# A change to a kernel

A Trainium2 kernel in raw Bass. Each change is traced through the code before it is run; then its result is given, and at the end why.

## The inputs

From the reference program:

~~~python
kernel_name = 'mk_xattn_ffn_d1_seqx_r8_b61e9e'
~~~

The reference program's inputs, by name, type and shape:

~~~text
x: float32 [64, 128, 128]
ctx_1024: float32 [64, 120, 128]
L0_xattn_wq: float32 [128, 128]
L0_xattn_bq: float32 [128]
L0_xattn_wk: float32 [128, 128]
L0_xattn_bk: float32 [128]
L0_xattn_wv: float32 [128, 128]
L0_xattn_bv: float32 [128]
L0_xattn_wo: float32 [128, 128]
L0_xattn_bo: float32 [128]
L0_ffn_gate_w: float32 [8, 128]
L0_ffn_expert_bias: float32 [8]
L0_ffn_w1: float32 [8, 128, 352]
L0_ffn_w2: float32 [8, 352, 128]
L0_ffn_w3: float32 [8, 128, 352]
~~~

## The kernel

This version passes the check below. Parts that the changes do not touch are left out, as marked.

~~~python
from collections import namedtuple
from contextlib import ExitStack
import concourse.bass as bass
from concourse import mybir
F32 = mybir.dt.float32
F32R = mybir.dt.float32r
BF16 = mybir.dt.bfloat16
I32 = mybir.dt.int32
U32 = mybir.dt.uint32
ALU = mybir.AluOpType
ACT = mybir.ActivationFunctionType
AX = mybir.AxisListType
P = 128
HEADS = 16
EPS = 1e-5
def due(n):
    return not isinstance(n, int) or n > 0
def at(step, i, count, first=0):
    if first <= i < count:
        step(i)
def build(nc, x, ctx_in, wqT, bq, wkT, bk, wvT, bv, woT, bo, gateT, ebias, w1, w2, w3, out):
    B, S, D = x.shape
    K = ctx_in.shape[1]
    DH = D // HEADS
    E, _, HID = w1.shape
    T = B * S
    SCALE = float(DH) ** -0.5
    QUADS, PAIRS, HALVES = B // 4, B // 2, 2 * B
    HC = (HID + P - 1) // P
    CHUNK = [min(P, HID - c * P) for c in range(HC)]
    EARLY = QUADS * 3 // 4
    UPTO = EARLY, QUADS - 2, QUADS - 1, QUADS
    LOTS = len(UPTO)
    CAP = T + P
    NT = 2 * T // P + E - 1
    NT0 = -(-(2 * 4 * S * EARLY - E * (P - 1)) // P)
    NT_UPTO = [2 * 4 * S * n // P + E - 1 for n in UPTO]
    NT_EARLY = NT_UPTO[0]
    assert NT0 <= P and NT - NT0 <= P
    HIDDEN_ACT = NT_EARLY + 6
    def sum_round(n):
        if n < EARLY:
            return NT_EARLY + 9 + n * 3 // 2
        return NT_UPTO[1] + 11 + 2 * (n - EARLY) if n < QUADS - 2 else NT_UPTO[2] + 8
    def summed_in(r):
        return [n for n in range(QUADS - 1) if sum_round(n) == r]
    SPARE = (E - 1) * P
    ROW = D + 1
    NOWHERE = 4 * T
    VW = 32
# ... lines 51 to 57 stand in the diff
        def sb(name, shape, dt=F32):
            return stack.enter_context(nc.sbuf_tensor(name, shape, dt))
        def ps(name, shape, dt=F32):
            return stack.enter_context(nc.psum_tensor(name, shape, dt))
        names = iter(range(10 ** 6))
        def sem(name):
            return stack.enter_context(nc.semaphore(name))
        wq_s, wk_s, wv_s, wo_s = (sb(n, [P, D]) for n in ("wq_s", "wk_s", "wv_s", "wo_s"))
        gate_s = sb("gate_s", [P, E])
        bq_s, bk_s, bqs_s = sb("bq_s", [P, 1]), sb("bk_s", [P, 1]), sb("bqs_s", [P, 1])
        bv_s, bo_b, bo_sum, eb_b = sb("bv_s", [P, 1]), sb("bo_b", [P, D]), sb("bo_sum", [P, D]), sb("eb_b", [P, E])
        w1_h, w1_l = sb("w1_h", [P, E * HID], F32R), sb("w1_l", [P, E * HID], F32R)
        w3_h, w3_l = sb("w3_h", [P, E * HID], F32R), sb("w3_l", [P, E * HID], F32R)
        w2_s = sb("w2_s", [P, HC, E * D])
        w_in = sb("w_in", [P, 2, HID])
        ident = sb("ident", [P, P])
        before = sb("before", [P, P], BF16)
        ones = sb("ones", [P, P], BF16)
        iota_e = sb("iota_e", [P, E])
        minus_half, unread = sb("minus_half", [P, 1]), sb("unread", [P, 1])
        place_of = sb("place_of", [P, B, 2], I32)
        padding = sb("padding", [P, ROW])
        x_s, c_s = sb("x_s", [P, 3, 2 * D]), sb("c_s", [P, 3, 2 * D])
        x2 = sb("x2", [P, B, D])
# ... lines 82 to 85 left out
        xn, xcT = sb("xn", [P, 4, D]), sb("xcT", [P, 2 * P + 2 * K])
        wq_p, wk_p = sb("wq_p", [P, D]), sb("wk_p", [P, D])
        qk = sb("qk", [P, 2, 4 * P + 4 * K], F32R)
        QH, QL, KH, KL = slice(0, 2 * P), slice(2 * P, 4 * P), slice(4 * P, 4 * P + 2 * K), slice(4 * P + 2 * K, 4 * P + 4 * K)
        qs, ks = sb("qs", [P, 3, 4, 2, 2, P], F32R), sb("ks", [P, 3, 4, 2 * K], F32R)
# ... lines 91 to 94 left out
        rden, on, onT = sb("rden", [P, 16, 2]), sb("on", [P, 2, D]), sb("onT", [P, 2 * P])
# ... lines 96 to 103 left out
        rows = sb("rows", [P, 4, 2, ROW])
# ... lines 105 to 114 left out
        tile_col = sb("tile_col", [P, 2, 2], I32)
        ends = sb("ends", [1, E], I32)
        t_exp, t_row = sb("t_exp", [1, 8 + (NT + 3) // 4 * 4], I32), sb("t_row", [1, NT], I32)
        NX = 12
        old_q = qs[:, :, :, :, :, :].rearrange("p r s e b q -> p r (s e b q)").bitcast(F32)
        xs = old_q[:, 2, 0:NX * ROW].rearrange("p (q r) -> p q r", q=NX)
        xsT_h, xsT_l = (qk[:, n, 0:4 * P].rearrange("p (q t) -> p q t", q=4) for n in range(2))
        free = 0
        act = v1[:, free:free + 2 * HID].rearrange("p (h n) -> p h n", h=2)
        free += 2 * HID
        hid = v1[:, free:free + 3 * HID].rearrange("p (h n) -> p h n", h=3)
        free += 3 * HID
        hidT = v1[:, free:free + 2 * HC * P].rearrange("p (h c t) -> p h c t", h=2, c=HC)
        free += 2 * HC * P
        y_s = v1[:, free:free + 4 * D].rearrange("p (q d) -> p q d", q=4)
        LG, YB = 4, 4
        both = old_q[:, 0:2, :].rearrange("p r n -> p (r n)").rearrange("p (y g k d) -> p y g k d", y=YB, g=LG, k=2)
        score_b, turned_b = ps("score_b", [P, 2, 512]), ps("turned_b", [P, 2, 512])
        u_b, m_a, m_b, m_c = (ps(n, [P, 512]) for n in ("u_b", "m_a", "m_b", "m_c"))
        h1_b, h3_b = (score_b[:, 0, :], turned_b[:, 0, :]), (score_b[:, 1, :], turned_b[:, 1, :])
        hT_b, y_b = m_a, u_b
        def xT_b(t):
            return m_a[:, t * P:t * P + P] if t < 2 else u_b[:, (t - 2) * P:(t - 1) * P] if t < 4 else m_c[:, 0:P]
        def turned_in_round(r):
# ... lines 139 to 145 stand in the diff
        ATTENTION = ("stats1 var1 eps1 mean1 rstd1 shift1 xn xbo T T_e qk qh ql kh kl v v_e S max mT nm_e ST exp PV "
                     "U back rden on onT onT_e O x2 stats2 var2 eps2 mean2 rstd2 shift2 xn2 xn2T xn2T_e logits "
                     "lmax lsub ex esum rsum prb biased top topi chosen gate_w gates pos row_of place_w places "
# ... lines 149 to 155 stand in the diff
        counted, table_out = sem("counted"), sem("table_out")
        EXPERTS = "xT xT_h xT_l h act hid hT hT_e y y_e".split()
        f = namedtuple("Experts", EXPERTS)(*[sem("f_" + n) for n in EXPERTS])
        tile_in = [sem(f"tile_in{n}") for n in range(NX)]
        tile_out = [sem(f"tile_out{n}") for n in range(4)]
# ... lines 161 to 169 stand in the diff
            return (w1, w1_h[:, cols], w1_l[:, cols], e) if n % 2 == 0 else (w3, w3_h[:, cols], w3_l[:, cols], e)
        def tile(step, t):
            if 0 <= t < NT:
                step(t, t % 4)
        def three_passes(eng, out, lhs, rhs, **where):
            (lh, ll), (rh, rl) = lhs, rhs
            eng.matmul(out, lh, rh, start=True, stop=False, **where)
            eng.matmul(out, lh, rl, start=False, stop=False, **where)
            return eng.matmul(out, ll, rh, start=False, stop=True, **where)
        def settled(eng):
            eng.nop(nofuse=True)
        @block.sync
        def _(eng):
            def load_x(p):
                if due(2 * p - 4): eng.wait_ge(c.xn, 2 * p - 4)
                if due(p - 2): eng.wait_ge(c.xbo, p - 2)
                eng.dma_start(x_s[:, p % 3, :].rearrange("p (b d) -> p b d", b=2),
                              x[2 * p:2 * p + 2, :, :].rearrange("b s d -> s b d")).then_inc(x_in[p % 3], 16)
            def load_c(p):
# ... lines 189 to 217 stand in the diff
                for a in range(2):
                    row = 64 * a + 63
                    eng.dma_start(qs[row:row + 1, p % 3, :, :, :, :].rearrange("p s e b q -> p (s e b) q").bitcast(F32),
                                  nm_s[HEADS * a:HEADS * a + HEADS, p % 2, :].bitcast(F32)).then_inc(nm_in, 16)
            def load_piece(n):
                whole, _, _, e = piece(n)
                if due(n - 1): eng.wait_ge(weights_l, n - 1)
                eng.dma_start(w_in[:, n % 2, :], whole[e, :, :]).then_inc(piece_in[n % 2], 16)
            load_x(0)
            load_c(0)
            for dst, src in ((wq_s, wqT), (wk_s, wkT), (wv_s, wvT)):
                eng.dma_start(dst[:, :], src).then_inc(weights, 16)
            def later(n):
                if 2 <= n < 2 + HC:
                    h = n - 2
                    eng.dma_start(
                        w2_s[0:CHUNK[h], h, :].rearrange("p (e n) -> p e n", e=E),
                        w2[:, h * P:h * P + CHUNK[h], :].rearrange("e p n -> p e n")).then_inc(ffn_weights, 16)
                if 5 <= n < 5 + E - 1:
                    if n == 5:
                        eng.wait_ge(pad_rows, 2)
                    r = E * CAP + (n - 5) * P
                    eng.dma_start(xs_dram[r:r + P, :], padding[:, :]).then_inc(spare_r, 16)
            end_rows = [eng.alloc_register(f"end_row{e}") for e in range(E)]
# ... lines 242 to 253 left out
            def read_table(i):
                n, first = (NT0, NT - NT0)[i], NT0 * i
                eng.wait_ge(table_out, 32 * (i + 1))
                for k, dst in enumerate((t_row[0:1, first:first + n], t_exp[0:1, 4 + first:4 + first + n])):
                    eng.dma_start(dst, table_dram[i, k:k + 1, 0:n]).then_inc(table, 16)
            def tiles_ready(i):
                for u in range(4):
                    eng.wait_ge(scat[u], 32 * (EARLY, QUADS)[i])
                if i == 1:
                    eng.wait_ge(padded, 16 * E)
                    eng.wait_ge(spare_r, 16 * (E - 1))
                eng.wait_ge(table, 32 * (i + 1))
            def tile_load(t, q):
                if t == 0: eng.wait_ge(c.ST, HALVES - 8)
                if due(t - NX + 1):
                    eng.wait_ge(f.xT, t - NX + 1)
                    eng.wait_ge(tile_out[q], ((t - NX) // 4 + 1) * 16)
                row = eng.value_load(t_row[0:1, t:t + 1], min_val=0, max_val=E * CAP + SPARE - P)
                eng.dma_start(xs[:, t % NX, :], xs_dram[bass.ds(row, P), :]).then_inc(tile_in[t % NX], 16)
            def results_there(n):
                for q in range(4):
                    eng.wait_ge(tile_out[q], 16 * ((n - q + 3) // 4))
            def y_load(n):
                q = n % YB
                if n < YB: eng.wait_ge(c.ST, HALVES)
                if due(n - YB + 1): eng.wait_ge(total, n - YB + 1)
# ... lines 280 to 300 stand in the diff
            for t in range(NT):
                if t == NT0 - 30:
                    write_table(1)
                if t == NT0 - 26:
                    read_table(1)
                if t == NT0 - 20:
                    pad_ends()
                if t == NT0:
                    tiles_ready(1)
                tile(tile_load, t)
                for n in summed_in(t - 1):
                    if n in UPTO or n == 0:
                        results_there(NT_UPTO[UPTO.index(n) + 1 if n else 0])
                    y_load(n)
            for n in range(QUADS):
                if n == QUADS - 1 or sum_round(n) >= NT - 1:
                    if n in UPTO:
                        results_there(NT_UPTO[UPTO.index(n) + 1])
                    y_load(n)
        @block.gpsimd
        def _(eng):
            made = [0]
            def const(ins):
# ... lines 324 to 331 left out
            const(eng.memset(ks[:, :, :, :].bitcast(F32), 1.0))
            assert made[0] == N_FIRST
            def other_consts():
# ... lines 335 to 344 left out
                for dst in (row_of[:, 1, 4, :], region[:, :]):
                    const(eng.iota(dst, [[CAP, E]], base=0, channel_multiplier=0, allow_small_or_imprecise_dtypes=True))
# ... lines 347 to 350 left out
                assert made[0] == N_CONSTS
                eng.memset(padding[:, 0:D], 0.0).then_inc(pad_rows, 1)
                eng.memset(padding[:, D:ROW].bitcast(I32), NOWHERE).then_inc(pad_rows, 1)
            def clear_values(p):
# ... lines 355 to 358 left out
                eng.memset(part.rearrange("p (n w) -> p n w", w=VW)[:, :, DH:DH + 1], 1.0).then_inc(cleared_v, 1)
            def rstd(m, var, used, eps, mean, rstd_, shift, mv, ve, mn, rs, sh):
                def run(n):
# ... lines 362 to 366 left out
                    eng.tensor_scalar(mn[:, h, :], mv[:, h, :, 0], -1.0, None, ALU.mult).then_inc(mean, 1)
# ... lines 368 to 373 left out
                    eng.tensor_tensor(sh[:, h, :], mn[:, h, :], rs[:, h, :], ALU.mult).then_inc(shift, 1)
                return run
            def keep_input(p):
                if p == 0:
                    eng.wait_ge(bo_ready, 1)
# ... lines 379 to 382 left out
            def gated_row(b, k):
# ... lines 384 to 389 left out
                eng.tensor_tensor(rows[:, u, k, 0:D], xn2[:, n % 2, u, :],
                                  gates[:, n % 2, u, k:k + 1].broadcast_to((P, D)), ALU.mult).then_inc(c.rows, 1)
            def placed_row(b, k):
                eng.tensor_copy(rows[:, b % 4, k, D:ROW].bitcast(I32), place_of[:, b, k:k + 1]).then_inc(c.placed, 1)
            def send(b, k):
# ... lines 395 to 397 left out
                eng.wait_ge(c.rows, 2 * b + k + 1)
                eng.wait_ge(c.placed, 2 * b + k + 1)
                settled(eng)
                eng.indirect_dma_start(
                    xs_dram, bass.IndirectOffsetOnAxis(ap=places[:, n % 2, u, k:k + 1], axis=0),
                    rows[:, u, k, :], None).then_inc(scat[u], 16)
# ... lines 404 to 452 left out
                if placed < sends: space()
                if r == 5:
                    rstd2(QUADS - 1)
                if r % 4 == 0 and placed < sends:
                    send_alone(first + placed // 2, placed % 2)
                    space()
                    placed += 1
        @block.vector
        def _(eng):
            def clear_queries(p):
                eng.memset(qs[:, p, :, :, :, :].bitcast(F32), 0.0).then_inc(cleared_q, 1)
            def stats1(b):
                p, u = b // 2, b % 2
                eng.wait_ge(x_in[p % 3], 16 * (p // 3 + 1))
                if due(b - 3): eng.wait_ge(c.var1, b - 3)
                settled(eng)
                eng.bn_stats(st1[:, b % 4, :], x_s[:, p % 3, u * D:u * D + D]).then_inc(c.stats1, 1)
            def var1(b):
                p, u = b // 2, b % 2
                eng.wait_ge(c.stats1, b + 1)
                if due(p - 1): eng.wait_ge(c.shift1, p - 1)
                settled(eng)
                eng.bn_aggr(mv1[:, p % 2, u, :], st1[:, b % 4, :]).then_inc(c.var1, 1)
# ... lines 476 to 488 stand in the diff
                p, u, h = g // 4, g // 2 % 2, g % 2
                eng.wait_ge(c.S, g + 1)
                if due(p - 1): eng.wait_ge(c.mT, p - 1)
                eng.tensor_reduce(nm[:, p % 2, :].rearrange("p (a h n u) -> p a h n u", a=2, h=2, u=2)[:, :, h, :, u],
                                  score_b[:, :, 0:4 * K].rearrange("p a (n k) -> p a n k", k=K),
                                  AX.X, ALU.max, negate=True).then_inc(c.max, 1)
            o_all = m_b[:, :].rearrange("p (t w) -> p t w", w=VW)
            def denominators(m):
                eng.wait_ge(c.back, m + 1)
                if due(m): eng.wait_ge(c.on, m)
                eng.reciprocal(rden[:, :, :], o_all[:, :, DH:2 * DH + 2:DH + 1]).then_inc(c.rden, 1)
            def divide(m):
                eng.wait_ge(c.rden, m + 1)
                if due(m): eng.wait_ge(c.onT, m)
                eng.tensor_tensor(on[:, :, :].rearrange("p b (t j d) -> p (b t) j d", j=2, d=DH),
                                  o_all[:, :, 0:2 * DH + 2].rearrange("p t (j e) -> p t j e", j=2)[:, :, :, 0:DH],
                                  rden[:, :, :].unsqueeze(3).broadcast_to((P, 16, 2, DH)), ALU.mult).then_inc(c.on, 1)
            def residual(m):
                eng.wait_ge(c.O, m + 1)
                eng.wait_ge(c.xbo, m + 1)
                two = x2[:, 2 * m:2 * m + 2, :].rearrange("p b d -> p (b d)")
                eng.tensor_tensor(two, m_c[:, 0:2 * D], two, ALU.add).then_inc(c.x2, 1)
            def stats2(b):
# ... lines 512 to 540 left out
            def probabilities(n):
                eng.wait_ge(c.rsum, n + 1)
                if due(n): eng.wait_ge(c.gate_w, n)
                eng.tensor_tensor(prb[:, :, :], ex[:, :, :], over_e(rsum[:, :]), ALU.mult).then_inc(c.prb, 1)
# ... lines 545 to 559 left out
            def one_hot(n):
                if n == 0: eng.wait_ge(consts, N_CONSTS)
# ... lines 562 to 568 left out
            def gate_parts(n):
                eng.wait_ge(c.chosen, n + 1)
                if due(n): eng.wait_ge(c.gates, n)
                eng.tensor_tensor(gate_w[:, :, :, :], chosen[:, n % 2, 0:4, :, :],
                                  prb[:, :, :].unsqueeze(2).broadcast_to((P, 4, 2, E)), ALU.mult).then_inc(c.gate_w, 1)
            def gate_sums(n):
                eng.wait_ge(c.gate_w, n + 1)
                if due(4 * n - 4): eng.wait_ge(c.rows, 8 * n - 8)
# ... lines 577 to 586 left out
            def place_parts(n):
# ... lines 588 to 590 left out
                eng.tensor_tensor(place_w[:, :, :, :], chosen[:, h, 0:4, :, :],
                                  row_of[:, h, 0:4, :].unsqueeze(2).broadcast_to((P, 4, 2, E)),
                                  ALU.mult).then_inc(c.place_w, 1)
# ... lines 594 to 608 left out
            def sums(out, parts):
                link(eng.tensor_reduce(out, parts, AX.X, ALU.add))
# ... lines 611 to 616 left out
            def first_counts():
# ... lines 618 to 620 left out
                link(eng.tensor_scalar(full[:, 0, :], ntile[:, 0, :], float(P), None, ALU.mult))
                link(eng.tensor_scalar(jump[:, 0:E], full[:, 0, :], -1.0, float(CAP), ALU.mult, ALU.add))
                link(eng.tensor_tensor(part[:, 0, :, :], upto_e[:, :, :],
                                       full[:, 0, :].unsqueeze(1).broadcast_to((P, E, E)), ALU.mult))
                sums(upto[:, 0, :], part[:, 0, :, :])
            def skipped(lots):
# ... lines 627 to 629 left out
                link(eng.tensor_tensor(skips[:, 0:n], passes[:, 0:n], jump[:, 0:n], ALU.mult))
# ... lines 631 to 641 left out
            def lots_of_rows():
# ... lines 643 to 646 left out
                link(eng.tensor_scalar(full[:, :, :], ntile[:, :, :], float(P), None, ALU.mult))
                link(eng.tensor_tensor(bound[:, 1:LOTS + 1, :], full[:, :, :],
                                       region[:, :].unsqueeze(1).broadcast_to(each), ALU.add))
            def lots_skips():
                starts = bound[:, :, :].rearrange("p l e -> p (l e)")
                n = LOTS * E
                link(eng.tensor_tensor(length[:, :, :], bound[:, 1:LOTS + 1, :], bound[:, 0:LOTS, :], ALU.subtract))
                link(eng.tensor_tensor(jump[:, 0:n - 1], starts[:, 1:n], starts[:, E:n + E - 1], ALU.subtract))
                link(eng.tensor_scalar(jump[:, n - 1:n], starts[:, n + E - 1:n + E], -1.0, float(E * CAP),
                                       ALU.mult, ALU.add))
            def lots_sums():
                each = (P, LOTS, E, E)
                link(eng.tensor_tensor(part[:, :, :, :], upto_e[:, :, :].unsqueeze(1).broadcast_to(each),
                                       length[:, :, :].unsqueeze(2).broadcast_to(each), ALU.mult))
                sums(upto[:, :, :], part[:, :, :, :])
            def lots_in_turn():
                for l in range(1, LOTS):
                    link(eng.tensor_tensor(upto[:, l, :], upto[:, l, :], upto[:, l - 1, E - 1:E].broadcast_to((P, E)),
                                           ALU.add))
            def second_rows():
                link(eng.tensor_tensor(skip[:, :], skip[:, :], bound[:, 0, 0:1], ALU.add))
                eng.tensor_tensor(tile_col[:, 1, 0:1], trow[:, :], skip[:, :], ALU.add).then_inc(counted, 1)
                link(eng.tensor_copy(whole_p[:, :], passed[:, :]))
                eng.tensor_scalar(tile_col[:, 1, 1:2], whole_p[:, :], E - 1, None, ALU.bitwise_and).then_inc(counted, 1)
            def bias_sum():
                eng.wait_ge(bo_p, 1)
                eng.tensor_tensor(bo_sum[:, :], bo_b[:, :], m_c[:, 0:D], ALU.add).then_inc(bo_ready, 1)
            for b in range(2):
                stats1(b)
# ... lines 676 to 685 stand in the diff
            for n in range(-6, QUADS - 1):
                if n == -3: bias_sum()
                at(var2, 4 * n - 4, B)
                at(logit_max, n - 2, QUADS)
                at(var2, 4 * n - 3, B)
                at(logit_shift, n - 2, QUADS)
                at(low_q, 2 * n + 4, PAIRS, 1)
                at(maxima, 8 * n + 10, HALVES)
                at(ex_sum, n - 2, QUADS)
                at(low_k, 2 * n + 4, PAIRS, 1)
                at(clear_queries, 2 * n + 5, 3)
                at(share, n - 2, QUADS)
                at(residual, 2 * n - 1, PAIRS)
                at(maxima, 8 * n + 11, HALVES)
                at(probabilities, n - 2, QUADS)
                at(var1, 4 * n + 14, B, 2)
                at(stats2, 4 * n - 2, B)
                at(bias, n - 2, QUADS)
                at(denominators, 2 * n, PAIRS)
                at(best, 4 * n - 8, B)
                at(stats2, 4 * n - 1, B)
                at(best, 4 * n - 7, B)
                at(best_index, 4 * n - 8, B)
                at(best, 4 * n - 6, B)
# ... lines 710 to 736 left out
                if n == -3:
                    low_q(0)
                    low_k(0)
                at(stats1, 4 * n + 18, B, 2)
                at(divide, 2 * n + 1, PAIRS)
                at(maxima, 8 * n + 16, HALVES)
                at(residual, 2 * n, PAIRS)
                at(low_part, n + 1, QUADS)
                at(stats2, 4 * n, B)
                at(stats2, 4 * n + 1, B)
                at(maxima, 8 * n + 17, HALVES)
                if n == EARLY + 1:
                    first_counts()
                    first_rows()
            def gated(t, q):
                h = q % 2
                eng.wait_ge(f.act, t + 1)
                if due(t - 2): eng.wait_ge(f.hT, t - 2)
                eng.tensor_tensor(hid[:, t % 3, :], h3_b[h][:, 0:HID], act[:, h, :], ALU.mult).then_inc(f.hid, 1)
            def hidden(t, q):
                h = q % 2
                eng.wait_ge(f.hT, t + 1)
                if due(t - 1): eng.wait_ge(f.y, t - 1)
                eng.tensor_copy(hidT[:, h, :, :],
# ... lines 761 to 767 stand in the diff
                q, whole = n % YB, x2[:, n * LG:n * LG + LG, :]
                eng.wait_ge(y_in[q], (n - q) * 4 + 16)
                eng.tensor_tensor(whole, whole, both[:, q, :, 0, :], ALU.add).then_inc(added, 1)
                eng.wait_ge(added, n + 1)
                eng.tensor_tensor(whole, whole, both[:, q, :, 1, :], ALU.add).then_inc(total, 1)
            def last_quads(r):
                if r == 2:
                    stats2(B - 4)
                    stats2(B - 3)
                if r == 3:
                    stats2(B - 2)
                    stats2(B - 1)
                if r == 4:
                    for b in range(B - 4, B):
                        var2(b)
                for n, first in ((QUADS - 2, 6), (QUADS - 1, 26)):
                    if r == first:
                        logit_max(n)
                        logit_shift(n)
                    if r == first + 2:
                        ex_sum(n)
                        share(n)
                    if r == first + 3:
# ... lines 791 to 843 left out
            best_index(4 * k + 2)
            best_index(4 * k + 3)
            one_hot(k)
            gate_parts(k)
            for r in range(NT + 3):
                if r == 3: residual(2 * n + 1)
                if r == 4: tile(tokens_low, 5)
                if r - 2 < HIDDEN_ACT: tile(hidden, r - 2)
                tile(gated, r)
                if r == 1:
                    residual(2 * n)
                    rank(k)
                for t in turned_in_round(r):
                    if t != 5: tile(tokens_low, t)
                if r == 1:
                    denominators(2 * n + 1)
                    divide(2 * n + 1)
                    place_parts(k)
                    gate_sums(k)
                    place_sums(k)
                last_quads(r)
                for n in summed_in(r):
                    add_up(n)
# ... lines 867 to 876 stand in the diff
            eng.dma_start(bv_s[:, :], bv.rearrange("(p a) -> p a", a=1)).then_inc(late_weights, 16)
            eng.dma_start(gate_s[:, :], gateT).then_inc(late_weights, 16)
            for dst, src in ((bo_b, bo), (eb_b, ebias)):
                n = src.shape[0]
                eng.dma_start(dst[:, :], src.rearrange("(a n) -> a n", a=1).broadcast_to((P, n))).then_inc(late_weights, 16)
            def normalise1(b):
                p, u = b // 2, b % 2
                eng.wait_ge(c.shift1, p + 1)
                if due(p - 1): eng.wait_ge(c.T, p - 1)
                eng.activation(xn[:, b % 4, :], x_s[:, p % 3, u * D:u * D + D], ACT.Identity,
                               bias=sh1[:, p % 2, u:u + 1], scale=rs1[:, p % 2, u:u + 1]).then_inc(c.xn, 1)
            def inputs(p):
                eng.wait_ge(c.T, p + 1)
                if due(p): eng.wait_ge(c.v, p)
                eng.activation(xcT[:, :], m_a[:, 0:2 * P + 2 * K], ACT.Copy).then_inc(c.T_e, 1)
# ... lines 892 to 902 stand in the diff
                part = 2 * HEADS * VW
                eng.wait_ge(c.v, p + 1)
                eng.wait_ge(cleared_v, min(2 * p + 2, 8))
                if due(4 * p - 12): eng.wait_ge(c.PV, 4 * p - 12)
                eng.activation(
                    v1[0:K, p % 4 * part:p % 4 * part + part].rearrange("k (n w) -> k n w", w=VW)[:, :, 0:DH],
                    m_a[0:K, 0:2 * D].rearrange("k (n d) -> k n d", d=DH), ACT.Copy).then_inc(c.v_e, 1)
            def shifts(p):
                eng.wait_ge(c.mT, p + 1)
                if due(p - 1): eng.wait_ge(nm_in, 32 * (p - 1))
                eng.activation(nm_s[:, p % 2, :], m_c[0:2 * HEADS, 0:P], ACT.Copy).then_inc(c.nm_e, 1)
            def exps(g):
                eng.wait_ge(c.ST, g + 1)
                if due(g - 1): eng.wait_ge(c.PV, g - 1)
                eng.activation(pT[0:K, g % 2 * 1024:g % 2 * 1024 + 1024].rearrange("k (a t) -> k a t", a=2),
                               turned_b[0:K, :, :], ACT.Exp).then_inc(c.exp, 1)
            def context(m):
                eng.wait_ge(c.PV, 4 * m + 4)
                if due(m): eng.wait_ge(c.back, m)
                eng.activation(uT[:, :], u_b[:, :], ACT.Copy).then_inc(c.U, 1)
            def heads(m):
                eng.wait_ge(c.onT, m + 1)
                if due(m): eng.wait_ge(c.O, m)
                eng.activation(onT[:, :], m_c[:, 0:2 * P], ACT.Copy).then_inc(c.onT_e, 1)
            def normalise2(b):
                n, u, h = b // 4, b % 4, b // 4 % 2
                eng.wait_ge(c.shift2, n + 1)
                if due(b - 7): eng.wait_ge(c.rows, 2 * b - 14)
# ... lines 931 to 944 left out
            for n in range(-6, QUADS - 2):
# ... lines 946 to 954 left out
                at(high_q, 2 * n + 7, PAIRS)
                at(high_k, 2 * n + 7, PAIRS)
                at(normalise2, 4 * n, B)
                at(normalise2, 4 * n + 1, B)
                at(exps, 8 * n + 17, HALVES)
                at(values, 2 * n + 7, PAIRS)
                at(shifts, 2 * n + 5, PAIRS)
                at(exps, 8 * n + 18, HALVES)
                at(normalise2, 4 * n + 2, B)
                at(normalise2, 4 * n + 3, B)
                at(inputs, 2 * n + 8, PAIRS)
                at(exps, 8 * n + 19, HALVES)
                at(normed, n, QUADS)
                at(high_q, 2 * n + 8, PAIRS)
                at(high_k, 2 * n + 8, PAIRS)
                at(heads, 2 * n + 3, PAIRS)
                at(normalise1, 4 * n + 18, B)
                at(normalise1, 4 * n + 19, B)
                at(router, n, QUADS)
                at(exps, 8 * n + 20, HALVES)
                at(context, 2 * n + 4, PAIRS)
                at(exps, 8 * n + 21, HALVES)
                at(values, 2 * n + 8, PAIRS)
# ... lines 978 to 984 stand in the diff
                h = q % 2
                eng.wait_ge(f.h, t + 1)
                if due(t - 1): eng.wait_ge(f.hid, t - 1)
                eng.activation(act[:, h, :], h1_b[h][:, 0:HID], ACT.Silu).then_inc(f.act, 1)
            def result(t, q):
                eng.wait_ge(f.y, t + 1)
                if due(t - q): eng.wait_ge(tile_out[q], (t - q) * 4)
                eng.activation(y_s[:, q, :], y_b[:, 0:D], ACT.Copy).then_inc(f.y_e, 1)
            def hidden(t, q):
                h = q % 2
                eng.wait_ge(f.hT, t + 1)
                if due(t - 1): eng.wait_ge(f.y, t - 1)
                eng.activation(hidT[:, h, :, :], hT_b[:, 0:HC * P].rearrange("p (c t) -> p c t", c=HC),
                               ACT.Copy).then_inc(f.hT_e, 1)
            def store(n):
                eng.wait_ge(total, n + 1)
                dst = out.rearrange("b s d -> s b d")[:, n * LG:n * LG + LG, :]
                eng.dma_start(dst, x2[:, n * LG:n * LG + LG, :]).then_inc(stored[n % YB], 16)
            n, m = QUADS - 2, QUADS - 1
            tile(tokens_high, 0)
            tile(tokens_high, 1)
            exps(HALVES - 2)
            exps(HALVES - 1)
# ... lines 1008 to 1043 left out
        def _(eng):
            eng.wait_ge(consts, N_FIRST)
            def bias_product():
                eng.wait_ge(late_weights, 16 * N_LATE)
                eng.matmul(m_c[:, 0:D], bv_s[:, 0:1].broadcast_to((P, P)), wo_s[:, :],
                           start=True, stop=True).then_inc(bo_p, 1)
# ... lines 1050 to 1052 left out
            def turn_inputs(p):
                eng.wait_ge(c_in[p % 3], 16 * (p // 3 + 1))
                eng.wait_ge(c.xn, 2 * p + 2)
                if due(p): eng.wait_ge(c.v_e, p)
                for u in range(2):
                    eng.transpose(m_a[:, u * P:u * P + P], xn[:, (2 * p + u) % 4, :], ident[:, :])
                for u in range(2):
                    ins = eng.transpose(m_a[:, 2 * P + u * K:2 * P + u * K + K], c_s[0:K, p % 3, u * D:u * D + D],
                                        ident[0:K, 0:K])
                ins.then_inc(c.T, 1)
            def project(p):
                if p == 0:
                    eng.wait_ge(ready, N_READY)
                eng.wait_ge(c.T_e, p + 1)
                eng.matmul(m_a[:, 0:2 * P], wq_p[:, :], xcT[:, 0:2 * P], start=True, stop=True)
                eng.matmul(m_a[:, 2 * P:2 * P + 2 * K], wk_p[:, :], xcT[:, 2 * P:2 * P + 2 * K],
                           start=True, stop=True).then_inc(c.qk, 1)
            def values(p):
                eng.wait_ge(c.ql, p + 1)
                eng.wait_ge(c.kl, p + 1)
                for u in range(2):
                    ins = eng.matmul(m_a[0:K, u * D:u * D + D], xcT[:, 2 * P + u * K:2 * P + u * K + K], wv_s[:, :],
                                     start=True, stop=True)
                ins.then_inc(c.v, 1)
            def scores(g):
                p, u, h = g // 4, g // 2 % 2, g % 2
                if g % 4 == 0:
                    eng.wait_ge(stacked_q, STACK_Q * (p + 1))
                    eng.wait_ge(stacked_k, STACK_K * (p + 1))
                if 0 < g < 8: keep_clock_up(6, u_b)
                if due(g): eng.wait_ge(c.max, g)
                for n in range(4):
                    s, e = 2 * h + n // 2, n % 2
                    for a in range(2):
                        rows_a = slice(64 * a, 64 * a + 63)
                        ins = eng.matmul(score_b[:, a, n * K:n * K + K], qs[rows_a, p % 3, s, e, u, :],
                                         ks[rows_a, p % 3, s, u * K:u * K + K],
                                         start=True, stop=True, tile_position=(64 * a, 0))
                ins.then_inc(c.S, 1)
            def turn_maxima(p):
                if p == 0: eng.wait_ge(bo_ready, 1)
                eng.wait_ge(c.max, 4 * p + 4)
                if p % 2 == 1:
                    if due(p - 2): eng.wait_ge(c.onT_e, p - 2)
                if due(p - 2 - p % 2): eng.wait_ge(c.x2, p - 2 - p % 2)
                eng.transpose(m_c[0:2 * HEADS, 0:P], nm[:, p % 2, :], ident[:, :]).then_inc(c.mT, 1)
            def turned_scores(g):
                p, u, h = g // 4, g // 2 % 2, g % 2
                if due(g): eng.wait_ge(c.exp, g)
                if g % 4 == 0:
                    if g == HALVES - 4: keep_clock_up(6, turned_b[:, 0, :])
                    eng.wait_ge(nm_in, 32 * (p + 1))
                for n in range(2):
                    s = 2 * h + n
                    for a in range(2):
                        rows_a = slice(64 * a, 64 * a + 64)
                        ins = eng.matmul(turned_b[0:K, a, n * 2 * P:n * 2 * P + 2 * P],
                                         ks[rows_a, p % 3, s, u * K:u * K + K], qs[rows_a, p % 3, s, :, u, :],
                                         start=True, stop=True, tile_position=(64 * a, 0))
                ins.then_inc(c.ST, 1)
            def mix(g):
# ... lines 1114 to 1119 left out
                for e in range(2):
                    for n in range(4):
                        s, a = n // 2, n % 2
                        w = (b % 8 * HEADS + 4 * (2 * h + s) + 2 * a + e) * VW - e * (DH + 1)
                        t = g % 2 * 1024 + a * 512 + (2 * s + e) * P
                        ins = eng.matmul(u_b[VW * n:VW * n + VW, col:col + P], v1[0:K, w:w + VW], pT[0:K, t:t + P],
# ... lines 1126 to 1150 left out
            def ranks(n):
                eng.wait_ge(c.chosen, n + 1)
                eng.wait_ge(c.on, min(2 * n + 5, PAIRS))
                if n == 0: eng.wait_ge(consts, N_CONSTS)
# ... lines 1155 to 1191 left out
            def up(t, q):
# ... lines 1193 to 1199 left out
                cols = bass.ds(e * HID, HID)
                three_passes(eng, h1_b[h][:, 0:HID], tok, (w1_h[:, cols], w1_l[:, cols]))
                three_passes(eng, h3_b[h][:, 0:HID], tok, (w3_h[:, cols], w3_l[:, cols])).then_inc(f.h, 1)
# ... lines 1203 to 1321 left out
def kernel(**inputs):
# ... lines 1323 to 1326 left out
    laid = {
        "x": inputs["x"], "ctx_in": inputs["ctx_1024"],
        "wqT": inputs[p + "wq"].T, "bq": inputs[p + "bq"], "wkT": inputs[p + "wk"].T, "bk": inputs[p + "bk"],
# ... lines 1330 to 1335 left out
    for name, value in laid.items():
        a = np.ascontiguousarray(value)
        arrays[f"in_{name}"] = a
        args[name] = nc.dram_tensor(f"in_{name}", a.shape, mybir.dt.from_np(a.dtype), kind="ExternalInput").ap()
    out = nc.dram_tensor("out_0", laid["x"].shape, F32, kind="ExternalOutput").ap()
# ... lines 1341 to 1343 left out
~~~

## The check

Each version is built for the chip and then run in the instruction-level simulator with its race detector on. The run must end, and the outputs must be finite and agree with the reference within bounds. A version can fail by a data race, a semaphore race, a deadlock, NaN or inf, wrong values, a read of memory that it has not written, or a refusal by the build. The simulator fills memory that was never written with NaN and refuses most reads of bytes that still belong to an earlier tile.

## Change 1, to the kernel above

~~~diff
--- before.py
+++ after.py
@@ -51,7 +51,6 @@
     B_Q = HEADS
     assert S == P and D == P and HEADS == 16 and DH == 8 and B % 4 == 0
     xs_dram = nc.dram_tensor("expert_rows", [E * CAP + SPARE, ROW], F32, kind="Internal").ap()
-    qk_dram = nc.dram_tensor("head_rows", [2, P, 4 * P + 4 * K], F32, kind="Internal").ap()
     y_dram = nc.dram_tensor("expert_results", [2 * T, D], F32, kind="Internal").ap()
     table_dram = nc.dram_tensor("tile_table", [2, 2, P], I32, kind="Internal").ap()
     with ExitStack() as stack:
@@ -139,7 +138,7 @@
             return {0: (), 1: (2, 3), 2: (), 3: (4,), 4: (5, 6)}.get(r, (r + 2,))
         weights, ffn_weights, consts = sem("weights"), sem("ffn_weights"), sem("consts")
         late_weights, cleared_q, cleared_v = sem("late_weights"), sem("cleared_q"), sem("cleared_v")
-        ready, bo_p, bo_ready = (sem(n) for n in ("ready", "bo_p", "bo_ready"))
+        ready, biases, bo_p, bo_ready = (sem(n) for n in ("ready", "biases", "bo_p", "bo_ready"))
         spare_r, linked, spaced = sem("spare_r"), sem("linked"), sem("spaced")
         weights_h, weights_l = sem("weights_h"), sem("weights_l")
         piece_in = [sem(f"piece_in{n}") for n in range(2)]
@@ -149,7 +148,7 @@
                      "rows placed").split()
         c = namedtuple("Attention", ATTENTION)(*[sem("a_" + n) for n in ATTENTION])
         x_in, c_in = [sem(f"x_in{n}") for n in range(3)], [sem(f"c_in{n}") for n in range(3)]
-        qk_out, nm_in = sem("qk_out"), sem("nm_in")
+        nm_in = sem("nm_in")
         stacked_q, stacked_k = sem("stacked_q"), sem("stacked_k")
         scat = [sem(f"scat{n}") for n in range(4)]
         table, ended, padded, pad_rows = sem("table"), sem("ended"), sem("padded"), sem("pad_rows")
@@ -161,9 +160,10 @@
         y_in = [sem(f"y_in{n}") for n in range(YB)]
         added, total, stored = sem("added"), sem("total"), [sem(f"stored{n}") for n in range(YB)]
         block = stack.enter_context(nc.Block())
-        N_WEIGHTS, N_LATE, N_FIRST, N_CONSTS, N_READY = 7, 5, 5, 16, 3
+        N_WEIGHTS, N_BIASES, N_LATE, N_FIRST, N_CONSTS, N_READY = 3, 12, 5, 5, 16, 5
         PIECES = 2 * E
         STACK_Q, STACK_K = 16 * 6, 16 * 3
+        Q_ROWS, K_ROWS = "d s e", "d e s"
         def piece(n):
             e = n // 2
             cols = slice(e * HID, e * HID + HID)
@@ -189,29 +189,21 @@
                 if due(p - 2): eng.wait_ge(c.T, p - 2)
                 eng.dma_start(c_s[0:K, p % 3, :].rearrange("p (b d) -> p b d", b=2),
                               ctx_in[2 * p:2 * p + 2, :, :].rearrange("b k d -> k b d")).then_inc(c_in[p % 3], 16)
-            def write_rows(p):
+            def stack_q(p):
                 eng.wait_ge(c.ql, p + 1)
-                eng.wait_ge(c.kl, p + 1)
-                if due(p - 1):
-                    eng.wait_ge(stacked_q, STACK_Q * (p - 1))
-                    eng.wait_ge(stacked_k, STACK_K * (p - 1))
-                eng.dma_start(qk_dram[p % 2], qk[:, p % 2, :].bitcast(F32)).then_inc(qk_out, 16)
-            def stack_q(p):
-                eng.wait_ge(qk_out, 16 * (p + 1))
                 if due(4 * p - 8): eng.wait_ge(c.ST, 4 * p - 8)
                 eng.wait_ge(cleared_q, min(p + 1, 3))
-                parts = qk_dram[p % 2].rearrange("(s x e) c -> e x s c", x=16, e=2)
                 for t, cols in enumerate((QH, QL, QH)):
                     for e in range(2):
                         eng.dma_start(qs[4 * e + t:P:8, p % 3, :, e, :, :].rearrange("p s b q -> p s (b q)").bitcast(F32),
-                                      parts[e, :, :, cols]).then_inc(stacked_q, 16)
+                                      qk[e:P:2, p % 2, cols].bitcast(F32)).then_inc(stacked_q, 16)
             def stack_k(p):
-                eng.wait_ge(qk_out, 16 * (p + 1))
+                eng.wait_ge(c.kl, p + 1)
                 eng.wait_ge(consts, N_FIRST)
                 if due(4 * p - 8): eng.wait_ge(c.ST, 4 * p - 8)
-                parts = qk_dram[p % 2].rearrange("(s x) c -> x s c", x=32)
                 for t, cols in enumerate((KH, KH, KL)):
-                    eng.dma_start(ks[t:P:4, p % 3, :, :].bitcast(F32), parts[:, :, cols]).then_inc(stacked_k, 16)
+                    eng.dma_start(ks[t:P:4, p % 3, :, :].bitcast(F32), qk[:, p % 2, cols].bitcast(F32)
+                                  ).then_inc(stacked_k, 16)
             def stack_maxima(p):
                 eng.wait_ge(c.nm_e, p + 1)
                 if due(4 * p - 8): eng.wait_ge(c.ST, 4 * p - 8)
@@ -280,21 +272,19 @@
                 src = y_dram.rearrange("(p b k) d -> p b k d", p=P, k=2)[:, n * LG:n * LG + LG, :, :]
                 eng.dma_start(both[:, q, :, :, :], src).then_inc(y_in[q], 16)
             for n in range(-6, QUADS - 2):
-                at(write_rows, 2 * n + 6, PAIRS)
                 at(load_c, 2 * n + 9, PAIRS, 1)
                 at(load_x, 2 * n + 10, PAIRS, 1)
                 at(stack_maxima, 2 * n + 4, PAIRS)
+                at(stack_q, 2 * n + 6, PAIRS)
                 at(stack_k, 2 * n + 6, PAIRS)
-                at(stack_q, 2 * n + 6, PAIRS)
                 at(load_x, 2 * n + 11, PAIRS, 1)
-                at(write_rows, 2 * n + 7, PAIRS)
                 at(load_c, 2 * n + 10, PAIRS, 1)
                 if n == QUADS - 3:
                     write_table(0)
                     read_table(0)
                 at(stack_maxima, 2 * n + 5, PAIRS)
+                at(stack_q, 2 * n + 7, PAIRS)
                 at(stack_k, 2 * n + 7, PAIRS)
-                at(stack_q, 2 * n + 7, PAIRS)
                 at(load_piece, n + 3, QUADS)
                 later(n)
             tiles_ready(0)
@@ -476,13 +466,13 @@
             def low_q(p):
                 eng.wait_ge(c.qh, p + 1)
                 eng.wait_ge(c.kh, p + 1)
-                if due(p - 1): eng.wait_ge(qk_out, 16 * (p - 1))
+                if due(p - 1): eng.wait_ge(stacked_q, STACK_Q * (p - 1))
                 eng.scalar_tensor_tensor(out=qk[:, p % 2, QL], in0=m_a[:, 0:2 * P], scalar=bqs_s[:, 0:1],
                                          in1=qk[:, p % 2, QH], op0=ALU.add, op1=ALU.subtract).then_inc(c.ql, 1)
             def low_k(p):
                 eng.wait_ge(c.qh, p + 1)
                 eng.wait_ge(c.kh, p + 1)
-                if due(p - 1): eng.wait_ge(qk_out, 16 * (p - 1))
+                if due(p - 1): eng.wait_ge(stacked_k, STACK_K * (p - 1))
                 eng.scalar_tensor_tensor(out=qk[:, p % 2, KL], in0=m_a[:, 2 * P:2 * P + 2 * K], scalar=bk_s[:, 0:1],
                                          in1=qk[:, p % 2, KH], op0=ALU.add, op1=ALU.subtract).then_inc(c.kl, 1)
             def maxima(g):
@@ -676,10 +666,12 @@
             for b in range(2):
                 var1(b)
             eng.wait_ge(weights, 16 * N_WEIGHTS)
-            for dst, src in ((wq_p, wq_s), (wk_p, wk_s)):
-                eng.tensor_scalar(dst[:, :].rearrange("p (h d e) -> p h e d", e=2, d=DH),
-                                  src[:, :].rearrange("p (h e d) -> p h e d", e=2, d=DH),
-                                  SCALE if src is wq_s else 1.0, None, ALU.mult).then_inc(ready, 1)
+            for dst, src, rows in ((wq_p, wq_s, Q_ROWS), (wk_p, wk_s, K_ROWS)):
+                for a in range(2):
+                    eng.tensor_scalar(dst[:, 64 * a:64 * a + 64].rearrange(f"p ({rows}) -> p s e d", s=4, e=2, d=DH),
+                                      src[:, :].rearrange("p (s a e d) -> p a s e d", s=4, a=2, e=2)[:, a],
+                                      SCALE if src is wq_s else 1.0, None, ALU.mult).then_inc(ready, 1)
+            eng.wait_ge(biases, 16 * N_BIASES)
             eng.tensor_scalar(bqs_s[:, :], bq_s[:, :], SCALE, None, ALU.mult).then_inc(ready, 1)
             clear_queries(0)
             link(eng.memset(t_exp[:, :], 0))
@@ -761,7 +753,9 @@
                                 hT_b[:, 0:HC * P].rearrange("p (c t) -> p c t", c=HC)).then_inc(f.hT_e, 1)
             def tokens_low(t, q):
                 eng.wait_ge(f.xT_h, t + 1 + (t < 4 and t % 2 == 0))
-                if t == 0: eng.wait_ge(qk_out, 16 * PAIRS)
+                if t == 0:
+                    eng.wait_ge(stacked_q, STACK_Q * PAIRS)
+                    eng.wait_ge(stacked_k, STACK_K * PAIRS)
                 if due(t - 3): eng.wait_ge(f.h, t - 3)
                 eng.tensor_tensor(xsT_l[:, q, :], xT_b(t), xsT_h[:, q, :], ALU.subtract).then_inc(f.xT_l, 1)
             def add_up(n):
@@ -867,10 +861,15 @@
             add_up(QUADS - 1)
         @block.scalar
         def _(eng):
-            for dst, src in ((bq_s, bq), (bk_s, bk)):
+            for h in range(2):
                 for e in range(2):
-                    eng.dma_start(dst[e:P:2, :], src.rearrange("(h e d a) -> e h d a", e=2, d=DH, a=1)[e]
-                                  ).then_inc(weights, 16)
+                    eng.dma_start(bq_s[64 * h + e:64 * h + 64:2, :],
+                                  bq.rearrange("(s a e d o) -> a e d s o", s=4, a=2, e=2, o=1)[h, e],
+                                  allow_slow_non_contiguous=True).then_inc(biases, 16)
+                for s in range(4):
+                    eng.dma_start(bk_s[64 * h + s:64 * h + 64:4, :],
+                                  bk.rearrange("(s a e d o) -> s a d e o", s=4, a=2, e=2, o=1)[s, h],
+                                  allow_slow_non_contiguous=True).then_inc(biases, 16)
             eng.wait_ge(consts, 1)
             eng.activation(unread[:, :], minus_half[:, :], ACT.Exp)
             eng.dma_start(wo_s[:, :], woT).then_inc(late_weights, 16)
@@ -892,11 +891,11 @@
             def high_q(p):
                 if p == 0: eng.wait_ge(ready, N_READY)
                 eng.wait_ge(c.qk, p + 1)
-                if due(p - 1): eng.wait_ge(qk_out, 16 * (p - 1))
+                if due(p - 1): eng.wait_ge(stacked_q, STACK_Q * (p - 1))
                 eng.activation(qk[:, p % 2, QH], m_a[:, 0:2 * P], ACT.Identity, bias=bqs_s[:, 0:1]).then_inc(c.qh, 1)
             def high_k(p):
                 eng.wait_ge(c.qk, p + 1)
-                if due(p - 1): eng.wait_ge(qk_out, 16 * (p - 1))
+                if due(p - 1): eng.wait_ge(stacked_k, STACK_K * (p - 1))
                 eng.activation(qk[:, p % 2, KH], m_a[:, 2 * P:2 * P + 2 * K], ACT.Identity,
                                bias=bk_s[:, 0:1]).then_inc(c.kh, 1)
             def values(p):
@@ -978,7 +977,9 @@
                 at(shifts, 2 * n + 6, PAIRS)
             def tokens_high(t, q):
                 eng.wait_ge(f.xT, t + 1 + (t < 4 and t % 2 == 0))
-                if t == 0: eng.wait_ge(qk_out, 16 * PAIRS)
+                if t == 0:
+                    eng.wait_ge(stacked_q, STACK_Q * PAIRS)
+                    eng.wait_ge(stacked_k, STACK_K * PAIRS)
                 if due(t - 3): eng.wait_ge(f.h, t - 3)
                 eng.activation(xsT_h[:, q, :], xT_b(t), ACT.Copy).then_inc(f.xT_h, 1)
             def silu(t, q):
~~~

### Trace

1. The diff, hunk by hunk.
 - DRAM `qk_dram` goes.
 - Semaphore `biases` comes, `qk_out` goes.
 - Constants: `N_WEIGHTS` 7→3, `N_BIASES` 12, `N_READY` 3→5, and `Q_ROWS`, `K_ROWS`.
 - Sync: `write_rows` goes; `stack_q` and `stack_k` copy from SBUF `qk` into `qs` and `ks`, waiting on `c.ql` and `c.kl`.
 - Sync loop: `stack_q` now precedes `stack_k`, and both follow `stack_maxima`.
 - Vector `low_q`, `low_k`: the reuse wait moves to `stacked_q`, `stacked_k`.
 - Vector setup: four permuting `tensor_scalar` into `wq_p`, `wk_p`, then a wait on `biases`.
 - `tokens_low`, `tokens_high`: they wait on both stacked semaphores.
 - Scalar: twelve bias DMAs; `high_q`, `high_k` get new reuse waits.

2. Is the head permutation still the same? Old q row: 16h+2d+e, h=2s+a, i.e. 32s+16a+2d+e for head 4s+2a+e. It went to partition 8(8a+d)+4e+t, slot s. New q column: 64a+8d+2s+e, filled from `(s a e d)`, the same head. `qk[e:P:2]` lists j=32a+4d+s, 64 rows. The destination `qs[4*e+t:P:8]` has 16 partitions x and 4 slots, in order 4x+s with x=8a+d. So j=4x+s exactly. Row 13 (a=0, d=1, s=2, e=1) has j=6, so x=1, s=2, partition 8+4+t. It agrees with the old place.

3. The same for k: column 64a+8d+4e+s equals 4x+s with x=16a+2d+e. The destination `ks[t:P:4]` is partition 4x+t, slot s, equal to 64a+8d+4e+t. It pairs with q on the same partition, head and depth. The row at 64a+63 would need t=3; t runs 0..2, so the maxima and ones rows stay untouched.

4. DMA shapes: q is [16,4,256] from [64,256], 16384 elements each; k is [32,4,2K] from [128,2K]. Could the builder refuse unequal shapes, or mis-address? The Trainium skill (DMA: Bandwidth & Descriptors) says a later dim of an SBUF pattern must not step partitions. As written, both sides step partitions in dim 0 only, and later destination dims step inside the partition. Retained `stack_maxima` copies [16,128] into [1,16,128], and the old bias load copied [8,8,1] into [64,1]. Element order therefore decides, and that order was matched above.

5. Bias rows. `bq_s[64*h+e:64*h+64:2]` has 32 partitions; source `[h, e]` is [8 d, 4 s, 1], giving row 64h+8d+2s+e, as in step 2. `bk_s[64*h+s:64*h+64:4]` has 16; the source is [8 d, 2 e, 1], giving 64h+8d+4e+s, as in step 3. Count: 2*(2+4)=12, so 192 is reached. The strided last dimension carries `allow_slow_non_contiguous=True`.

6. Setup waits. `weights` now gets only `wq_s`, `wk_s`, `wv_s`: 48 = 16*3. Four permutes plus `bqs_s` make `ready` 5, equal to `N_READY`. Is `bk_s` read early? `bqs_s` is made after the `biases` wait, and `high_q(0)` waits for 5 before `high_k(0)` on the same queue. `low_k` sits on vector after its own wait. Each permute has three free dims over SBUF, both views [P,4,2,8]. The loop name `rows` is local to the vector function; `gated_row` and `send` are in gpsimd's.

7. Who orders source writes before the DMA? `stack_q(p)` waits `c.ql` p+1, and `low_q(p)` first waits `c.qh` p+1, so QH and QL are both written. `stack_k(p)` has `c.kl`, which follows `c.kh`. Closed by those two lines.

8. Reuse of `qk[:, p % 2]`. At p=2, `high_q` and `low_q` wait 96 and `high_k`, `low_k` wait 48: batch 0. At p=5 the wait is 384, batches 0..3, and batch 3 is the last user of slot 1. At `PAIRS-1` it is 96*(PAIRS-2), batches through PAIRS-3. The numbers are right.

9. Can batch p-1 increments meet the wait meant for p-2? `stack_q(p-1)` may be issued while p-2 is in flight, and the Trainium skill (DMA: Bandwidth & Descriptors) warns that two DMAs sharing a semaphore can fill a count on silicon. What bounds it: before `stack_q(p)`, sync runs `stack_maxima(p-2)`, which needs `nm_e`, `max` and hence `scores(p-2)`, so batch p-2 is counted. Batches p-1 and p may still overlap. The retained `scores` wait 96*(p+1) meets this same overlap with p+1, and so did the removed `write_rows` wait. The exposure is one the checked version already had at the same semaphore and distance; it leaves a residue of doubt.

10. The removed `write_rows` wait also held back `stack_q(p)`. Destination slot `p % 3` is protected by `c.ST` 4p-8, all groups of pair p-3, and by `cleared_q`. Nothing else relied on it.

11. Deadlock? `high_q(2n+8)` now needs `stack_q(2n+6)`, behind `stack_maxima(2n+4)` and `load_x(2n+10)`. `shifts(2n+4)` is at the end of ACT iteration n-1, earlier. `load_x(2n+10)` wants `c.xn` 4n+16, i.e. `normalise1` through 4n+15, also in n-1. `load_c(2n+9)` wants `c.T` 2n+7, earlier still. `high_q(2n+9)` needs `stack_q(2n+7)`: `shifts(2n+5)` is in ACT iteration n and the consumer in n+1. First trip: `high_q(2)` at n=-3 needs `stack_q(0)`, which needs `low_q(0)` at vector n=-3, fed by `high_q(0)` at ACT n=-4. Vector `low_q(2n+4)` needs batch 2n+2, whose `stack_maxima(2n)` needs maxima through 8n+3, long issued.

12. One link is not fully printed: `load_x(2n+10)` also waits `c.xbo` 2n+8, and gpsimd's loop order is left out. The old `high_q(2n+9)` already depended on `c.xbo` 2n+9 through `write_rows(2n+7)`, the same lead of one pair, so no tighter cycle is visible.

13. End: `xsT_h` and `xsT_l` overlay `qk`. Both first token steps wait 96*PAIRS and 48*PAIRS, covering every DMA read. Closed.

14. Weighing: permutations, counts and reuse waits agree, and no certain fault was met. The riskiest new access is the ACT/DVE overwrite of `qk[:, p % 2]` while direct copies read it, closed by `STACK_Q * (p - 1)` and `STACK_K * (p - 1)`; next are the reshaping SBUF copies and the tighter queue chain. The forecast is a pass.

Verdict before the run: it passes the check (chance of passing: 82 in 100).

### Result

The version failed with a semaphore race.

~~~text
SemaphoreRace: PE (I-13371) waits for semaphore $184 stacked_q >= 96, which can be met by SP (I-71) (incremented it to 16), SP (I-72) (incremented it to 32), SP (I-73) (incremented it to 48), SP (I-74) (incremented it to 64), SP (I-75) (incremented it to 80), SP (I-76) (incremented it to 96) and also by SP (I-75) (incremented it to 80), SP (I-76) (incremented it to 96), SP (I-89) (incremented it to 112), SP (I-90) (incremented it to 128), SP (I-91) (incremented it to 144), SP (I-92) (incremented it to 160): on hardware the wait may pass after either.
~~~

## Trying a fix

PE's wait `stacked_q` >= 96 is `scores(0)`, meant for the six SP copies I-71 to I-76 of `stack_q(0)`. I-89 to I-92 belong to `stack_q(1)`; with I-75 and I-76 they also give six times 16. The changed `stack_q(1)` waits only for `c.ql`, `cleared_q`, neither ordered after batch 0 or PE's wait. Formerly it waited for `qk_out` 32: `write_rows(1)`, queued behind batch 0, raised it with strongly ordered increments, so batch 0 had landed. Removing that hop, which step 9 took for no added exposure, set off the race. `stack_k` has the same slip. Each batch must start after the previous batch's full count; a wait in each stacker protects every consumer, where moving PE's wait protects one.

~~~diff
--- before.py
+++ after.py
@@ -191,4 +191,5 @@
                               ctx_in[2 * p:2 * p + 2, :, :].rearrange("b k d -> k b d")).then_inc(c_in[p % 3], 16)
             def stack_q(p):
+                if due(p): eng.wait_ge(stacked_q, STACK_Q * p)
                 eng.wait_ge(c.ql, p + 1)
                 if due(4 * p - 8): eng.wait_ge(c.ST, 4 * p - 8)
@@ -199,4 +200,5 @@
                                       qk[e:P:2, p % 2, cols].bitcast(F32)).then_inc(stacked_q, 16)
             def stack_k(p):
+                if due(p): eng.wait_ge(stacked_k, STACK_K * p)
                 eng.wait_ge(c.kl, p + 1)
                 eng.wait_ge(consts, N_FIRST)
~~~

At `STACK_Q * p` and `STACK_K * p` only batches through p-1 have been issued, so both new waits are exact, and every later increment follows the counted ones. That also serves the reuse waits on ACT and Vector. The awaited copies are already issued, so no deadlock cycle arises. The `nm_in` batches appear ordered through `exps` and `shifts`. What remains is a fault hidden behind this stop, in the reshaping copies or another order that `qk_out` gave; a pass is more likely. Chance of passing: 85 in 100.

The patched version passed the check.

The pass bears out that batch 1 on `stacked_q` had to be ordered after batch 0 or after PE's wait. The try's "Each batch must start after the previous batch's full count" is stricter than the rule: a batch ordered after every wait on the earlier count is safe too. The patch cures the fault and keeps the direct copies, but gives up the overlap of one batch's copies with the next, and SP's later loads queue behind the new waits. The check does not prove the `stacked_k` wait on its own, and the patched version was not run on a chip.

## Why change 1 failed

The rule comes from the message, since a wait must be met by one set of increments, and from the Trainium skill (DMA: Bandwidth & Descriptors): DMAs in flight that share a semaphore can fill a count early. Before the change, the `qk_out` wait at the head of each stacker kept the batches apart. On a chip, the matmuls in `scores` could read `qs` rows that have not landed.

The trace in hindsight. Step 9 asked the right question and dismissed it. It granted that "Batches p-1 and p may still overlap", then held that "The exposure is one the checked version already had". It compared the retained `scores` wait and the removed `stacked_q` wait of `write_rows`, and passed over `eng.wait_ge(qk_out, 16 * (p + 1))` at the head of the old `stack_q`. That wait kept the next batch from being issued early, so neither of the two old waits met the overlap that step 9 ascribes to them. Its "so batch p-2 is counted" also fails, because it rests on the `scores` wait, which could itself be met early.

Step 10 took up only the removed wait inside `write_rows`, so it missed the `qk_out` wait as well. Step 14's "no certain fault was met" rested on step 9. Step 14 also calls the overwrite of `qk[:, p % 2]` closed by `STACK_Q * (p - 1)` and `STACK_K * (p - 1)`. With batches p-2 and p-1 both in flight on one semaphore, those counts could be met early in the same way; in the patched version they are exact, because batch p-1 is issued only after batch p-2 has its full count. The permutations and the arithmetic of the counts stand.

To carry over. When a change removes a DMA round trip and its completion wait, check whether that wait also kept successive batches on one semaphore apart. For each wait on a shared count, ask whether the next batch is ordered after that wait, or after the increments that the wait counts; either is enough, and with neither the wait can race.
